# A change to a kernel

A Trainium2 kernel in raw Bass. Each change is traced through the code before it is run; then its result is given, and at the end why.

## The inputs

From the reference program:

~~~python
kernel_name = 'mk_gnn_preln_d1_gnn_r8_2806d4'
_drawn_inputs = setup_inputs
def setup_inputs(seed: int=0):
    np.random.seed(seed)
    _w = jnp.asarray
    def _rec_inputs():
        import jax
        import jax.numpy as jnp
        _gk = jax.random.key(seed)
        x = -0.000202 + 1 * jax.random.normal(jax.random.fold_in(_gk, 1), (12500, 64), jnp.float32)
        src = jax.random.randint(jax.random.fold_in(_gk, 2), (400000,), 0, 12500, jnp.int32)
        dst = jax.random.randint(jax.random.fold_in(_gk, 3), (400000,), 0, 12500, jnp.int32)
        _o = jnp.argsort(dst, stable=True)
        src = src[_o]
        dst = dst[_o]
        return (x, src, dst)
    x, src, dst = _rec_inputs()
    def _L0_gnn_setup():
        import jax, jax.numpy as jnp
        import numpy as np
        N_NODES = 12500
        N_EDGES = 200000
        IN_CH = 64
        OUT_CH = 64
        key = jax.random.key(seed)
        k1, k2, k3, k4 = jax.random.split(key, 4)
        x = jax.random.normal(k1, (N_NODES, IN_CH), dtype=jnp.float32)
        edge_index = jax.random.randint(k2, (2, N_EDGES), 0, N_NODES, dtype=jnp.int64)
        W1 = jax.random.normal(k3, (2 * IN_CH, OUT_CH), dtype=jnp.float32) * (1.0 / np.sqrt(2 * IN_CH))
        b1 = jnp.zeros((OUT_CH,), dtype=jnp.float32)
        W2 = jax.random.normal(k4, (OUT_CH, OUT_CH), dtype=jnp.float32) * (1.0 / np.sqrt(OUT_CH))
        b2 = jnp.zeros((OUT_CH,), dtype=jnp.float32)
        return {'x': x, 'edge_index': edge_index, 'W1': W1, 'b1': b1, 'W2': W2, 'b2': b2}
    _L0_gnn_all = _L0_gnn_setup()
    _L0_gnn_in = {k: v for k, v in _L0_gnn_all.items() if k in ('W1', 'b1', 'W2', 'b2')}
    del _L0_gnn_all
    return {'x': x, 'src': src, 'dst': dst, 'L0_gnn_W1': _L0_gnn_in['W1'], 'L0_gnn_b1': _L0_gnn_in['b1'], 'L0_gnn_W2': _L0_gnn_in['W2'], 'L0_gnn_b2': _L0_gnn_in['b2']}
def setup_inputs(seed=0):
    import zlib
    import numpy as np
    out = dict(_drawn_inputs(seed))
    spreads = {'L0_gnn_b1': (0.0, 0.1), 'L0_gnn_b2': (0.0, 0.1)}
    factors = {}
    for name, (base, spread) in spreads.items():
        noise = np.random.default_rng([zlib.crc32(name.encode()), seed]).standard_normal(out[name].shape)
        drawn = base * np.exp(spread * noise) if base else spread * noise
        out[name] = jnp.asarray(drawn.astype(out[name].dtype))
    for name, factor in factors.items():
        out[name] = (out[name] * factor).astype(out[name].dtype)
    return out
~~~

## The kernel

This version passes the check below. Parts that the changes do not touch are left out, as marked.

~~~python
from contextlib import ExitStack
import concourse.bass as bass
from concourse import mybir
F32 = mybir.dt.float32
BF16 = mybir.dt.bfloat16
FP16 = mybir.dt.float16
I32 = mybir.dt.int32
ALU = mybir.AluOpType
ACT = mybir.ActivationFunctionType
AX_X = mybir.AxisListType.X
FLT_MAX = 3.4028234663852886e38
EPS = 1e-5
P = 128
def edge_conv(nc, x, src, dst, W1, b1, W2, b2, out):
    N, C = x.shape
    E = src.shape[0]
    TILES = E // P
    CHUNK = 12
    RING = 26
    ITERS = TILES // (CHUNK * RING)
    CHUNKS = ITERS * RING
    TAIL = TILES - CHUNKS * CHUNK
    assert E == P * TILES and 0 < TAIL <= 8 and TAIL % 2 == 1
    W = CHUNK * C
    GROUP = 8
    GROUPS = (CHUNK + GROUP - 1) // GROUP
    NP = 125
    NJ = N // NP
    assert NP * NJ == N
    PIECES, PJ = 5, NJ // 5
    BLOCK = 320
    SAMPLES = E // BLOCK
    SCOLS = SAMPLES // NP
    assert SCOLS * NP == SAMPLES
    BLK_RING = 23
    BATCH = 10
    SEARCHES = NJ + 1
    AE_RING = 2
    KEEP = RING // 2
    SQUARES_AT, BLOCKS_AT = RING - 15, RING - 13
    assert RING % AE_RING == 0 and RING % 2 == 0 and BLK_RING * BLOCK <= 13 * W
    ZW, ZREP = 1250, 2
    ZEROS = TILES * C // (ZW * ZREP)
    OUT_OF_RANGE = float(1 << 22)
    OCTET = 8
    PAGES = -(-N // (OCTET * P))
    PARTS = 3
    QUARTER = 32
    assert N - (PAGES - 1) * OCTET * P <= OCTET * QUARTER and PARTS * QUARTER <= P
    KEYS_AHEAD, MATCH_AHEAD, PICK_AHEAD, CHOOSE_AHEAD = 4, 3, 2, 1
    FREE = 2
    GATHERED = CHUNK - 1
    PAGES_FIRST = PAGES // 2 + 1
    with ExitStack() as ctx:
        def sb(name, shape, dt=F32):
            return ctx.enter_context(nc.sbuf_tensor(name, shape, dt))
        def psum(name, shape, dt=F32):
            return ctx.enter_context(nc.psum_tensor(name, shape, dt))
        def sem(name):
            return ctx.enter_context(nc.semaphore(name))
        a_table = nc.dram_tensor("a_table", [N, C], F32).ap()
        b_table = nc.dram_tensor("b_table", [N, C], F32).ap()
        a_edges = nc.dram_tensor("a_edges", [E, C], F32).ap()
        states = nc.dram_tensor("states", [E, C], F32).ap()
        rows = sb("rows", [P, RING, W])
        a_fill = sb("a_fill", [P, AE_RING, W])
        state = sb("state", [P, 2, W])
        zt = sb("zt", [P, GROUPS, 512])
        src_idx = sb("src_idx", [P, RING, CHUNK], I32)
        same = sb("same", [P, TILES + CHUNK])
        keep = sb("keep", [P, KEEP, 2, CHUNK])
        dst_all = sb("dst_all", [P, TILES + 1], I32)
        shared = sb("shared", [P, PAGES * PARTS * OCTET * C // 2])
        xs = shared[:, 0:NJ * C].rearrange("p (j c) -> p j c", c=C)
        table = shared[:, :].bitcast(BF16).rearrange("p (g t w) -> p g t w", t=PARTS, w=OCTET * C)
        page = a_fill[:, :, :].rearrange("p s w -> p (s w)")[:, 0:2 * OCTET * C].rearrange(
            "p (s w) -> p s w", s=2)
        a_rows = sb("a_rows", [P, NJ, C])
        squares = rows[:, SQUARES_AT:SQUARES_AT + 2, :].rearrange("p s w -> p (s w)")[:, 0:PJ * C]
        ht = sb("ht", [P, 2, 256])
        blocks = rows[:, BLOCKS_AT:, :].rearrange("p s w -> p (s w)").bitcast(I32)[:, 0:BLK_RING * BLOCK].rearrange(
            "p (s k) -> p s k", k=BLOCK)
# ... lines 83 to 128 left out
        key_is = dst_all[:, 0:PAGES * P].bitcast(BF16).rearrange(
            "p (s g e) -> p s g e", s=2, e=P)
        behind = dst_all[:, PAGES * P:PAGES * P + P + OCTET * C + RING * OCTET]
        key_diag = behind[:, 0:P].bitcast(FP16).rearrange("p (s e) -> p s e", s=2)
        masked = behind[:, P:P + OCTET * C].bitcast(F32).rearrange(
# ... lines 134 to 167 left out
        ht_ps = sem("ht_ps")
        ht_ready = sem("ht_ready")
        ab_ps = sem("ab_ps")
        a_ready = sem("a_ready")
        b_ready = sem("b_ready")
        w1_ready = sem("w1_ready")
        b_stored = sem("b_stored")
        a_stored = sem("a_stored")
        scatter_ready = sem("scatter_ready")
        a_scattered = sem("a_scattered")
        lane_idx_ready = sem("lane_idx_ready")
        first_count = sem("first_count")
        fill_init = sem("fill_init")
        diag_ready = sem("diag_ready")
        caps_ps = sem("caps_ps")
        caps_ready = sem("caps_ready")
        same_ready = sem("same_ready")
        src_first = sem("src_first")
        chunk_open = sem("chunk_open")
        src_loaded = [sem(f"src_loaded{s}") for s in range(RING // 2)]
        gathered = [sem(f"gathered{s}") for s in range(RING)]
        a_loaded = [sem(f"a_loaded{s}") for s in range(AE_RING)]
        a_free = sem("a_free")
        keep_ready = sem("keep_ready")
        z_ready = sem("z_ready")
# ... lines 193 to 215 left out
        picked = sem("picked")
        chosen = sem("chosen")
        bits_split = sem("bits_split")
        bits_converted = sem("bits_converted")
# ... lines 220 to 222 left out
        out_nodes = out.rearrange("(p j) c -> p j c", p=NP)
        a_nodes = a_table.rearrange("(p j) c -> p j c", p=NP)
        b_nodes = b_table.rearrange("(p j) c -> p j c", p=NP)
        src_lanes = src.rearrange("(p t) -> p t", p=P)
        dst_lanes = dst.rearrange("(p t) -> p t", p=P)
        dst_blocks = dst.rearrange("(b k) -> b k", k=BLOCK)
        a_lanes = a_edges.rearrange("(p t) c -> p (t c)", p=P)
        state_lanes = states.rearrange("(p t) c -> p (t c)", p=P)
        def at(index, column):
            return bass.IndirectOffsetOnAxis(ap=index[:, column:column + 1], axis=0)
        def pairs(tiles):
            return [(k, min(2, tiles - k)) for k in range(0, tiles, 2)]
        def groups(tiles):
            return [(g, min(GROUP, tiles - g * GROUP)) for g in range((tiles + GROUP - 1) // GROUP)]
        block = ctx.enter_context(nc.Block())
        @block.sync
        def _(sp):
# ... lines 240 to 249 left out
            sp.dma_start(src_idx[:, :, :].rearrange("p r k -> p (r k)"),
                         src_lanes[:, 0:RING * CHUNK]).then_inc(src_first, 16)
            sp.dma_start(dst_all[:, 1:], dst_lanes).then_inc(dst_loaded, 16)
            zero_row = state[:, :, :].rearrange("p s w -> p (s w)")[:, 0:ZW].rearrange(
                "p (r w) -> p r w", r=1).to_broadcast((P, ZREP, ZW))
            sp.wait_ge(zero_row_set, 1)
            store_b = {9 + 2 * q: q for q in range(PIECES)}
            def clear(z, half, turn):
                if turn is not None:
                    sp.wait_ge(zeros_stored[half], turn)
                sp.dma_start(a_lanes[:, bass.ds(z * ZW * ZREP, ZW * ZREP)].rearrange("p (r w) -> p r w", w=ZW),
                             zero_row).then_inc(zeros_stored[half], 16)
            def load_page(g):
# ... lines 263 to 267 left out
                first_row = g * OCTET * P
                full = min(P, (N - first_row) // OCTET)
                part = b_table[first_row:first_row + full * OCTET, :].rearrange("(l e) c -> l (e c)", e=OCTET)
                rest = (N - first_row) % OCTET if full < P else 0
                for top in range(0, PARTS * QUARTER, QUARTER) if g == PAGES - 1 else (0,):
                    sp.dma_start(page[top:top + full, g % 2, :], part).then_inc(page_loaded[g % 2], 16)
                    if rest:
                        sp.dma_start(page[top + full:top + full + 1, g % 2, 0:rest * C],
                                     b_table[N - rest:N, :].rearrange("(o e) c -> o (e c)", o=1)
                                     ).then_inc(page_loaded[g % 2], 16)
            BUSY = 18
            for z in range(BUSY):
                clear(z, z % 2, 16 * (z // 2) if z >= 2 else None)
                if z in store_b:
                    q = store_b[z]
# ... lines 283 to 292 left out
            for k in range(RING // 2):
                sp.sem_inc(src_loaded[k], 32)
            for half in range(2):
                sp.wait_ge(zeros_stored[half], 16 * ZEROS // 2)
            sp.wait_ge(a_scattered, 16 * NJ)
            sp.wait_ge(page_part, PAGES * PARTS)
            sp.wait_ge(bits_split, KEYS_AHEAD)
            def load_a(c, k, tiles=CHUNK):
                sp.wait_ge(a_free, c + 1)
                sp.dma_start(a_fill[:, k % AE_RING, 0:tiles * C],
                             a_lanes[:, bass.ds(c * W, tiles * C)]).then_inc(a_loaded[k % AE_RING], 16)
            with sp.Fori(0, ITERS - 1) as i:
                for k in range(RING):
                    load_a(i * RING + k, k)
                    sp.wait_ge(gathered[k], (i + 1) * 16 * GATHERED)
                    sp.dma_start(src_idx[:, k, :], src_lanes[:, bass.ds((i * RING + RING + k) * CHUNK, CHUNK)]
                                 ).then_inc(src_loaded[k // 2], 16)
            for k in range(RING):
                load_a((ITERS - 1) * RING + k, k)
                if k == 0:
                    sp.wait_ge(gathered[0], ITERS * 16 * GATHERED)
                    sp.dma_start(src_idx[:, 0, 0:TAIL], src_lanes[:, CHUNKS * CHUNK:TILES]
                                 ).then_inc(src_loaded[0], 16)
                    sp.sem_inc(src_loaded[0], 16)
                    sp.sem_inc(src_loaded[1], 32)
            load_a(CHUNKS, RING, TAIL)
            sp.wait_ge(picked, CHUNKS + PICK_AHEAD + FREE)
            sp.wait_ge(head_stored, 16)
            sp.dma_start(xs[0:NP, :, :], x_nodes).then_inc(x_again, 16)
            for g in range(NJ // BATCH):
                sp.wait_ge(out_ready, g + 1)
                sp.dma_start(out_nodes[:, g * BATCH:(g + 1) * BATCH, :],
                             a_rows[0:NP, g * BATCH:(g + 1) * BATCH, :]).then_inc(out_stored, 16)
            sp.wait_ge(out_stored, 16 * (NJ // BATCH))
        @block.gpsimd
        def _(pool):
            nc.gpsimd.iota(rank_i[:, :], pattern=[[1, P + 1]], base=0, channel_multiplier=0).then_inc(pool_ranks, 1)
            nc.gpsimd.iota(page_i[:, :], pattern=[[P, PAGES]], base=0, channel_multiplier=1).then_inc(pool_ranks, 1)
            nc.gpsimd.iota(nid_i[0:NP, :], pattern=[[1, SEARCHES]], base=0, channel_multiplier=NJ).then_inc(pool_const, 1)
            nc.gpsimd.memset(ones[:, :], 1.0).then_inc(pool_step, 1)
            nc.gpsimd.memset(ident[:, :], 0.0).then_inc(pool_step, 1)
            nc.gpsimd.iota(lane_i[:, 0:1], pattern=[[0, 1]], base=-1, channel_multiplier=TILES).then_inc(pool_const, 1)
            pool.wait_ge(pool_step, 2)
            nc.gpsimd.affine_select(out=ident[:, :], in_=ident[:, :], compare_op=ALU.not_equal, fill=1.0, base=0,
                                    pattern=[[-1, P]], channel_multiplier=1).then_inc(pool_const, 1)
            def gather_chunk(slot, tiles=GATHERED):
                for t in range(tiles):
                    nc.gpsimd.indirect_dma_start(
                        out=rows[:, slot, t * C:(t + 1) * C], out_offset=None,
                        in_=b_table, in_offset=at(src_idx[:, slot, :], t)).then_inc(gathered[slot], 16)
            def search(a, b):
                for j in range(a, min(b, SEARCHES)):
                    if j >= BLK_RING:
                        pool.wait_ge(blk_used, j - BLK_RING + 1)
                    nc.gpsimd.indirect_dma_start(
                        out=blocks[0:NP, j % BLK_RING, :], out_offset=None,
                        in_=dst_blocks, in_offset=at(blk_idx[0:NP, :], j)).then_inc(blk_loaded[j % BLK_RING], 16)
            pool.wait_ge(blk_ready, 1)
            search(0, SEARCHES)
            pool.wait_ge(src_first, 16)
            pool.wait_ge(b_stored, 16 * PIECES)
            for c in range(RING - 1):
                if c == BLOCKS_AT:
                    pool.wait_ge(blk_used, SEARCHES)
                gather_chunk(c)
            pool.wait_ge(scatter_ready, 1)
            for half in range(2):
                pool.wait_ge(zeros_stored[half], 16 * ZEROS // 2)
            def scatter_a(a, b):
                for j in range(a, b):
                    nc.gpsimd.indirect_dma_start(
                        out=a_edges, out_offset=at(first_idx[0:NP, :], j), in_=a_rows[0:NP, j, :], in_offset=None,
                        bounds_check=E - 1, oob_is_err=False).then_inc(a_scattered, 16)
            scatter_a(0, BATCH)
            pool.wait_ge(lane_idx_ready, 1)
            pool.wait_ge(a_stored, 16)
            nc.gpsimd.indirect_dma_start(
                out=a_fill[:, AE_RING - 1, W - C:W], out_offset=None,
                in_=a_table, in_offset=at(dst_all[:, :], 1)).then_inc(fill_init, 16)
            scatter_a(BATCH, NJ)
            gather_chunk(RING - 1)
            with pool.Fori(1, ITERS) as i:
                for k in range(RING):
                    pool.wait_ge(z_turned, (i * RING + k - RING + 1) * GROUPS)
                    pool.wait_ge(src_loaded[k // 2], (i + 1) * 32)
                    pool.sem_inc(chunk_open, 1)
                    gather_chunk(k)
            pool.wait_ge(z_turned, (CHUNKS - RING + 1) * GROUPS)
            pool.wait_ge(src_loaded[0], (ITERS + 1) * 32)
            gather_chunk(0, TAIL)
            pool.wait_ge(state_stored[0], 16 * (CHUNKS // 2 + 2))
            pool.wait_ge(state_stored[1], 16 * (CHUNKS // 2 + 1))
            nc.gpsimd.indirect_dma_start(
                out=head[:, :], out_offset=None, in_=states, in_offset=at(lane_i, 1)).then_inc(head_loaded, 16)
            pool.wait_ge(head_ready, 1)
            nc.gpsimd.indirect_dma_start(
                out=states, out_offset=at(lane_i, 1), in_=head_new[:, :], in_offset=None).then_inc(head_stored, 16)
            pool.wait_ge(head_stored, 16)
            pool.wait_ge(maxima_preset, 1)
            for j in range(NJ):
                nc.gpsimd.indirect_dma_start(
                    out=a_rows[0:NP, j, :], out_offset=None, in_=states, in_offset=at(last_idx[0:NP, :], j),
                    bounds_check=E - 1, oob_is_err=False).then_inc(maxima[j // BATCH], 16)
        @block.scalar
        def _(act):
            act.dma_start(smp_i[0:NP, :], dst_blocks[:, 0:1].rearrange("(p m) o -> p (m o)", p=NP),
                          allow_slow_non_contiguous=True).then_inc(samples_loaded, 16)
            act.dma_start(dst_all[1:P, 0:1], dst_lanes[0:P - 1, TILES - 1:TILES],
                          allow_slow_non_contiguous=True).then_inc(dst_loaded, 16)
            for h in range(2):
# ... lines 403 to 405 left out
            def count_blocks(until):
                for j in range(counted[0], until):
                    act.wait_ge(blk_loaded[j % BLK_RING], 16 * (j // BLK_RING + 1))
                    if j >= 2:
                        act.wait_ge(blk_used, j - 1)
                    nc.scalar.activation(junk_act[0:NP, j % 2 * BLOCK:(j % 2 + 1) * BLOCK], blocks[0:NP, j % BLK_RING, :],
                                         ACT.Sign, scale=-1.0, bias=nid_half[0:NP, j:j + 1],
                                         accum_out=below[0:NP, j:j + 1]).then_inc(blk_used, 1)
                counted[0] = until
            def square(q):
                act.wait_ge(centred, q + 1)
                if q >= 1:
                    act.wait_ge(var_ready, q)
                nc.scalar.activation(squares[0:NP, :], xs[0:NP, q * PJ:(q + 1) * PJ, :].rearrange("p j c -> p (j c)"),
                                     ACT.Square).then_inc(squared, 1)
            def deviation(q):
                act.wait_ge(var_ready, q + 1)
                nc.scalar.activation(stat[0:NP, q, 3, :], stat[0:NP, q, 2, :], ACT.Sqrt, scale=1.0 / C,
                                     bias=eps[0:NP, :]).then_inc(sd_ready, 1)
            def evacuate(g):
                if g < NJ // 4:
                    act.wait_ge(ht_ps, g + 1)
                    if g >= 2:
                        act.wait_ge(ab_ps, g - 1)
                    nc.scalar.activation(ht[:, g % 2, 0:2 * NP], ps_t[:, g % 2, 0:2 * NP], ACT.Relu).then_inc(ht_ready, 1)
                if g >= 1:
                    act.wait_ge(a_ready, g)
                    nc.scalar.activation(xs[0:NP, 4 * (g - 1):4 * g, :],
                                         ps_m[0:NP, (g - 1) % 2, :].rearrange("p (j w) -> p j w", j=4)[:, :, C:2 * C],
                                         ACT.Copy).then_inc(b_ready, 1)
# ... lines 436 to 447 left out
            act.wait_ge(lane_idx_ready, 1)
            nc.scalar.activation(junk_act[:, 0:TILES], dst_all[:, 1:], ACT.Sign, scale=-1.0, bias=lane[:, 0:1],
                                 accum_out=lane[:, 1:2]).then_inc(first_count, 1)
            def flags(c, k, tiles=CHUNK):
                now = same[:, bass.ds(c * CHUNK, CHUNK)]
                nc.scalar.activation(keep[:, k % KEEP, 0, :], now, ACT.Relu)
                nc.scalar.activation(keep[:, k % KEEP, 1, :], now, ACT.Copy, scale=FLT_MAX).then_inc(keep_ready, 1)
            def spread_keys(c, k):
                act.wait_ge(bits_split, c + 1)
                act.wait_ge(octets_marked, c - 1 + FREE)
                nc.scalar.activation(key_octet[:, k % 2, :], key_bits[:, k % 2, :], ACT.Copy).then_inc(bits_converted, 1)
                act.wait_ge(bits_converted, c + 1)
                act.wait_ge(keys_turned, c - 1 + FREE)
                nc.scalar.activation(key_diag[:, k % 2, :], ident_h[:, :], ACT.Copy,
                                     scale=key_octet[:, k % 2, 0:1]).then_inc(keys_spread, 1)
            def mask(c, k):
                act.wait_ge(picked, c + 1 + FREE)
                act.wait_ge(octets_marked, c + 1 + FREE)
                act.wait_ge(chosen, c + FREE)
                for o in range(OCTET):
                    last = nc.scalar.activation(masked[:, o, :], ps_g[:, k % 2, o * C:(o + 1) * C], ACT.Copy,
                                                scale=octet_is[:, k % RING, o:o + 1])
                last.then_inc(octet_masked, 1)
            def step(c, k, tiles=CHUNK):
                if tiles == CHUNK:
                    flags(c + 1, k + 1)
                    spread_keys(c + KEYS_AHEAD, k + KEYS_AHEAD)
                for g, n in groups(tiles):
                    act.wait_ge(z_turned, c * GROUPS + g + 1)
                    full = n // 2 * P
                    last = nc.scalar.activation(zt[:, g, 0:full], ps_t[:, g, 0:full], ACT.Relu)
                    if n % 2:
                        last = nc.scalar.activation(zt[0:C, g, full:full + P], ps_t[0:C, g, full:full + P], ACT.Relu)
                    last.then_inc(relu_done, 1)
                if tiles == CHUNK:
                    mask(c + CHOOSE_AHEAD, k + CHOOSE_AHEAD)
                act.wait_ge(max_step, c * CHUNK + tiles + 1)
                act.dma_start(state_lanes[:, bass.ds(c * W, tiles * C)], state[:, k % 2, 0:tiles * C]
                              ).then_inc(state_stored[k % 2], 16)
            for g in range(PAGES):
# ... lines 488 to 491 left out
                if g == 0:
                    act.wait_ge(b_stored, 16 * PIECES)
                for t in range(PARTS):
                    if t >= 1:
                        act.wait_ge(page_left, 1 + g * (PARTS - 1) + t)
                    nc.scalar.activation(table[:, g, t, :], page[:, g % 2, :], ACT.Copy).then_inc(page_part, 1)
            act.wait_ge(page_part, PAGES * PARTS)
            for t in range(1, PARTS):
                quarter = slice(t * QUARTER, (t + 1) * QUARTER)
                nc.scalar.activation(table[quarter, PAGES - 1, 0, :], table[quarter, PAGES - 1, t, :],
                                     ACT.Copy).then_inc(table_ready, 1)
            act.wait_ge(same_ready, 1)
            flags(0, 0)
            for half in range(2):
                act.sem_inc(state_stored[half], 16)
            act.sem_inc(octet_masked, FREE)
            act.sem_inc(keys_spread, FREE)
            for c in range(-KEYS_AHEAD, 0):
                spread_keys(c + KEYS_AHEAD, c + KEYS_AHEAD)
            mask(0, 0)
            act.wait_ge(a_scattered, 16 * NJ)
            nc.scalar.activation(a_rows[0:NP, :, :], b2_rows[0:NP, :].rearrange("p (o c) -> p o c", o=1)
                                 .to_broadcast((NP, NJ, C)), ACT.Copy, scale=-1.0).then_inc(maxima_preset, 1)
            with act.Fori(0, ITERS) as i:
                for k in range(RING):
                    step(i * RING + k, k)
            step(CHUNKS, 0, TAIL)
            act.wait_ge(state_stored[0], 16 * (CHUNKS // 2 + 2))
            act.wait_ge(state_stored[1], 16 * (CHUNKS // 2 + 1))
        @block.tensor
        def _(pe):
            pe.wait_ge(samples_marked, 1)
# ... lines 524 to 529 left out
            def turn_h(g):
                if 4 * g % PJ == 0:
                    pe.wait_ge(h_ready, 4 * g // PJ + 1)
                if g >= 2:
                    pe.wait_ge(ht_ready, g - 1)
                for a in range(2):
                    last = nc.tensor.transpose(ps_t[:, g % 2, a * NP:(a + 1) * NP],
                                               xs[0:NP, 4 * g + 2 * a:4 * g + 2 * a + 2, :].rearrange("p j c -> p (j c)"),
                                               ident[0:NP, 0:NP])
                last.then_inc(ht_ps, 1)
            def products(g):
                pe.wait_ge(ht_ready, g + 1)
                if g >= 2:
                    pe.wait_ge(a_ready, g - 1)
                    pe.wait_ge(b_ready, g - 1)
                for a in range(2):
                    last = nc.tensor.matmul(ps_m[0:NP, g % 2, a * 2 * P:(a + 1) * 2 * P], ht[:, g % 2, a * NP:(a + 1) * NP],
                                            w1_diag[:, :, :, :].rearrange("p h w n -> p (h w n)"), start=True, stop=True)
                last.then_inc(ab_ps, 1)
# ... lines 549 to 563 left out
            def turn_keys(c, k):
                pe.wait_ge(keys_spread, c + 1 + FREE)
                pe.wait_ge(keys_matched, c - 1 + FREE)
                nc.tensor.matmul(ps_k[k % 2], ones_h[:, :], key_diag[:, k % 2, :], start=True, stop=True).then_inc(keys_turned, 1)
            def pick(c, k, pages):
                half = k % 2
                if pages[0] == 0:
                    pe.wait_ge(keys_matched, c + 1 + FREE)
                    pe.wait_ge(octet_masked, c - 1 + FREE)
                for g in pages:
                    for t in range(PARTS if g < PAGES - 1 else 1):
                        last = nc.tensor.matmul(ps_g[:, half, :], key_is[:, half, g, :], table[:, g, t, :],
                                                start=(g, t) == (0, 0), stop=g == PAGES - 1)
                if pages[-1] == PAGES - 1:
                    last.then_inc(picked, 1)
            def step(c, k, tiles=CHUNK):
                whole = tiles == CHUNK
                for g, n in groups(tiles):
                    pe.wait_ge(z_ready, c * GROUPS + g + 1)
                    for a, m in pairs(n):
                        t = g * GROUP + a
                        last = nc.tensor.transpose(ps_t[0:m * C, g, a * C:a * C + P],
                                                   rows[:, k, t * C:(t + m) * C], ident[:, :])
                    last.then_inc(z_turned, 1)
                if whole:
                    pick(c + PICK_AHEAD, k + PICK_AHEAD, range(PAGES_FIRST))
                for g, n in groups(tiles):
                    pe.wait_ge(relu_done, c * GROUPS + g + 1)
                    for a, m in pairs(n):
                        last = nc.tensor.matmul(ps_m[:, g, a * C:(a + m) * C], zt[0:m * C, g, a * C:a * C + P],
                                                w2_pair[0:m * C, 0:m * C], start=True, stop=True)
                    last.then_inc(messages, 1)
                if whole:
                    turn_keys(c + KEYS_AHEAD, k + KEYS_AHEAD)
                    pick(c + PICK_AHEAD, k + PICK_AHEAD, range(PAGES_FIRST, PAGES))
# ... lines 599 to 609 left out
            step(CHUNKS, 0, TAIL)
            pe.wait_ge(max_step, CHUNKS * CHUNK + TAIL + 1)
            nc.tensor.transpose(ps_s[0:C, P:2 * P], state[:, 0, (TAIL - 1) * C:TAIL * C], ident[:, :]).then_inc(last_turned, 1)
            pe.wait_ge(carry_ready, 1)
            nc.tensor.transpose(ps_s[:, 2 * P:2 * P + C], carry_cap[:, :], ident[0:C, 0:C]).then_inc(carry_turned, 1)
        @block.vector
        def _(dve):
            steps = [0]
            def link(instruction):
                steps[0] += 1
                instruction.then_inc(dve_step, 1)
                dve.wait_ge(dve_step, steps[0])
# ... lines 622 to 647 left out
            dve.wait_ge(pool_const, 3)
            nc.vector.tensor_scalar(nid_half[0:NP, :], nid_i[0:NP, :], -0.5, None, ALU.add).then_inc(consts_set, 1)
            dve.wait_ge(samples_counted, 1)
            link(nc.vector.tensor_scalar(blk[0:NP, :], ps_s[0:NP, 0:SEARCHES], -1.0, 0.0, ALU.add, ALU.max))
# ... lines 652 to 658 left out
            def piece(q):
                return xs[0:NP, q * PJ:(q + 1) * PJ, :]
            def spread(values):
                return values.rearrange("p (j o) -> p j o", o=1).to_broadcast((NP, PJ, C))
            def centre(q):
                dve.wait_ge(x_loaded[q], 16)
                s = stat[0:NP, q, :, :]
                link(nc.vector.tensor_reduce(s[:, 0, :], piece(q), AX_X, ALU.add))
                link(nc.vector.tensor_scalar(s[:, 1, :], s[:, 0, :], 1.0 / C, None, ALU.mult))
                nc.vector.tensor_tensor(piece(q), piece(q), spread(s[:, 1, :]), ALU.subtract).then_inc(centred, 1)
            def scale(q):
                s = stat[0:NP, q, :, :]
                dve.wait_ge(squared, q + 1)
                nc.vector.tensor_reduce(s[:, 2, :], squares[0:NP, :].rearrange("p (j c) -> p j c", c=C),
                                        AX_X, ALU.add).then_inc(var_ready, 1)
                dve.wait_ge(sd_ready, q + 1)
                link(nc.vector.reciprocal(s[:, 4, :], s[:, 3, :]))
                nc.vector.tensor_tensor(piece(q), piece(q), spread(s[:, 4, :]), ALU.mult).then_inc(h_ready, 1)
# ... lines 677 to 681 left out
            def lanes():
                dve.wait_ge(dst_loaded, 32)
                nc.vector.tensor_scalar(lane[:, 0:1], dst_all[:, 1:2], 0.5, None, ALU.add).then_inc(lane_idx_ready, 1)
                link(nc.vector.tensor_tensor(same[:, 0:TILES], dst_all[:, 1:], dst_all[:, 0:TILES], ALU.is_equal))
                link(nc.vector.tensor_tensor(lane[:, 2:3], dst_all[:, 1:2], dst_all[:, TILES:TILES + 1], ALU.is_equal))
                link(nc.vector.tensor_tensor(lane[:, 3:4], lane[:, 2:3], same[:, 0:1], ALU.mult))
                dve.wait_ge(pool_const, 3)
                nc.vector.tensor_scalar(diag[:, 0, :], ident[:, :], same[:, 0:1], None, ALU.mult)
                nc.vector.tensor_scalar(diag[:, 1, :], ident[:, :], lane[:, 3:4], None, ALU.mult).then_inc(diag_ready, 1)
                dve.wait_ge(diag_ready, 1)
                nc.vector.tensor_scalar(same[:, 0:TILES], same[:, 0:TILES], 2.0, -1.0, ALU.mult, ALU.add).then_inc(same_ready, 1)
                dve.wait_ge(caps_ps, 1)
                link(nc.vector.tensor_scalar(caps[:, :, :].rearrange("p f q -> p (f q)"), ps_s[0:C, 0:2 * P],
                                             2.0, -1.0, ALU.mult, ALU.add))
                link(nc.vector.tensor_scalar(caps[:, :, :], caps[:, :, :], FLT_MAX, None, ALU.mult))
            for g in range(NJ // 4):
                dve.wait_ge(ab_ps, g + 1)
                nc.vector.tensor_tensor(a_rows[0:NP, 4 * g:4 * g + 4, :],
                                        ps_m[0:NP, g % 2, :].rearrange("p (j w) -> p j w", j=4)[:, :, 0:C],
                                        b1_rows[0:NP, :].rearrange("p (o c) -> p o c", o=1).to_broadcast((NP, 4, C)),
                                        ALU.add).then_inc(a_ready, 1)
            lanes()
            dve.wait_ge(blk_used, SEARCHES)
            link(nc.vector.tensor_scalar(below[0:NP, :], below[0:NP, :], 0.5, BLOCK / 2.0, ALU.mult, ALU.add))
            link(nc.vector.scalar_tensor_tensor(first[0:NP, :], blk[0:NP, :], float(BLOCK), below[0:NP, :], ALU.mult, ALU.add))
            link(nc.vector.tensor_tensor(empty[0:NP, :], first[0:NP, 0:NJ], first[0:NP, 1:SEARCHES], ALU.is_equal))
            nc.vector.scalar_tensor_tensor(first_idx[0:NP, :], empty[0:NP, :], OUT_OF_RANGE, first[0:NP, 0:NJ],
                                           ALU.mult, ALU.add).then_inc(scatter_ready, 1)
            link(nc.vector.tensor_scalar(tmp_n[0:NP, :], first[0:NP, 1:SEARCHES], -1.0, 0.0, ALU.add, ALU.max))
            nc.vector.scalar_tensor_tensor(last_idx[0:NP, :], empty[0:NP, :], OUT_OF_RANGE, tmp_n[0:NP, :],
                                           ALU.mult, ALU.add)
            dve.wait_ge(first_count, 1)
            link(nc.vector.tensor_scalar(lane[:, 4:5], lane[:, 1:2], float(TILES), 0.5, ALU.add, ALU.mult))
            link(nc.vector.tensor_copy(lane[:, 5:6], lane_i[:, 0:1]))
            nc.vector.tensor_tensor(lane_i[:, 1:2], lane[:, 4:5], lane[:, 5:6], ALU.add).then_inc(caps_ready, 1)
            nc.vector.tensor_copy(ident_h[:, :], ident[:, :])
            link(nc.vector.tensor_copy(page_keys[:, :], page_i[:, :]))
            for t in range(1, PARTS):
                quarter = page_keys[t * QUARTER:(t + 1) * QUARTER, PAGES - 1:PAGES]
                nc.vector.tensor_scalar(quarter, quarter, -float(t * QUARTER), None, ALU.add)
            nc.vector.tensor_copy(octets[:, :], rank[:, 0:OCTET]).then_inc(picks_set, 1)
            for g in range(PAGES):
                for t in range(PARTS - 1):
                    dve.wait_ge(page_part, g * PARTS + t + 1)
                    nc.vector.tensor_tensor(page[:, g % 2, :], page[:, g % 2, :], table[:, g, t, :],
                                            ALU.subtract).then_inc(page_left, 1)
            for half in range(2):
                dve.wait_ge(zeros_stored[half], 16 * ZEROS // 2)
            nc.vector.memset(state[:, 1, W - C:W], -FLT_MAX).then_inc(a_free, AE_RING - 1)
            dve.wait_ge(fill_init, 16)
            dve.wait_ge(a_free, AE_RING - 1)
            dve.wait_ge(picks_set, 1)
            dve.sem_inc(max_step, 1)
            dve.sem_inc(octets_marked, FREE)
            dve.sem_inc(keys_matched, FREE)
            dve.sem_inc(chosen, FREE)
            dve.wait_ge(src_first, 16)
            def fill_ready(c, k, i):
                slot = k % AE_RING
                dve.wait_ge(a_loaded[slot], (i * (RING // AE_RING) + k // AE_RING + 1) * 16)
                dve.wait_ge(keep_ready, c + 1)
            def fill(c, k, t):
                slot = k % AE_RING
                if t == 0:
                    before = a_fill[:, (slot - 1) % AE_RING, W - C:W]
                else:
                    before = a_fill[:, slot, (t - 1) * C:t * C]
                    dve.wait_ge(fill_step, c * CHUNK + t)
                if t == 1:
                    dve.sem_inc(a_free, 1)
                here = a_fill[:, slot, t * C:(t + 1) * C]
                nc.vector.scalar_tensor_tensor(here, before, keep[:, k % KEEP, 0, t:t + 1], here,
                                               ALU.mult, ALU.add).then_inc(fill_step, 1)
            def add(c, k, i, tiles=CHUNK):
                dve.wait_ge(fill_step, (c + 1) * CHUNK)
                if tiles == CHUNK:
                    dve.wait_ge(gathered[k], (i + 1) * 16 * GATHERED)
                    dve.wait_ge(chosen, c + 1 + FREE)
                else:
                    dve.wait_ge(gathered[k], (ITERS * GATHERED + tiles) * 16)
                for g, n in groups(tiles):
                    part = slice(g * GROUP * C, (g * GROUP + n) * C)
                    nc.vector.tensor_tensor(rows[:, k, part], rows[:, k, part], a_fill[:, k % AE_RING, part],
                                            ALU.add).then_inc(z_ready, 1)
            def maximum(c, k, t):
                half = k % 2
                g, r = divmod(t, GROUP)
                if r == 0:
                    dve.wait_ge(messages, c * GROUPS + g + 1)
                if t == 0:
                    before = state[:, 1 - half, W - C:W]
                else:
                    before = state[:, half, (t - 1) * C:t * C]
                dve.wait_ge(max_step, c * CHUNK + t + 1)
                nc.vector.scalar_tensor_tensor(state[:, half, t * C:(t + 1) * C], before,
                                               keep[:, k % KEEP, 1, t:t + 1], ps_m[:, g, r * C:(r + 1) * C],
                                               ALU.min, ALU.max).then_inc(max_step, 1)
            def split_src(c, k, i):
                column = src_idx[:, k, CHUNK - 1:CHUNK]
                dve.wait_ge(src_loaded[k // 2], (i + 1) * 32)
                dve.wait_ge(keys_spread, c - 1 + FREE)
                nc.vector.tensor_scalar(key_bits[:, k % 2, 0:1], column, 3, None, ALU.logical_shift_right)
                nc.vector.tensor_scalar(key_bits[:, k % 2, 1:2], column, OCTET - 1, None,
                                        ALU.bitwise_and).then_inc(bits_split, 1)
            def mark_octets(c, k):
                dve.wait_ge(bits_converted, c + 1)
                nc.vector.tensor_scalar(octet_is[:, k, :], octets[:, :], key_octet[:, k % 2, 1:2], None,
                                        ALU.is_equal).then_inc(octets_marked, 1)
            def match_keys(c, k):
                half = k % 2
                dve.wait_ge(keys_turned, c + 1 + FREE)
                dve.wait_ge(picked, c - 1 + FREE)
                nc.vector.tensor_tensor(
                    key_is[:, half, :, :],
                    ps_k[half].rearrange("p (o e) -> p o e", o=1).to_broadcast((P, PAGES, P)),
                    page_keys[:, :].rearrange("p (g o) -> p g o", o=1).to_broadcast((P, PAGES, P)),
                    ALU.is_equal).then_inc(keys_matched, 1)
            def choose(c, k):
                dve.wait_ge(octet_masked, c + 1 + FREE)
                nc.vector.tensor_reduce(rows[:, k, W - C:W], masked[:, :, :].rearrange("p o c -> p c o"),
                                        AX_X, ALU.add).then_inc(chosen, 1)
            def prepare_picks(c, k, i, match=True):
                def ahead(chunks):
                    return c + chunks, (k + chunks) % RING
                split_src(*ahead(KEYS_AHEAD), i + (k + KEYS_AHEAD) // RING)
                if match:
                    match_keys(*ahead(MATCH_AHEAD))
                mark_octets(*ahead(KEYS_AHEAD))
            for c in range(-KEYS_AHEAD, 0):
                prepare_picks(c, c, 0, match=c >= -MATCH_AHEAD)
            choose(0, 0)
            LEAD = 2
            fill_ready(0, 0, 0)
            for t in range(CHUNK):
                fill(0, 0, t)
            with dve.Fori(0, ITERS) as i:
                for k in range(RING):
                    c = i * RING + k
                    add(c, k, i)
                    prepare_picks(c, k, i)
                    fill_ready(c + 1, (k + 1) % RING, i + (k + 1) // RING)
                    dve.wait_ge(state_stored[k % 2], (i * (RING // 2) + k // 2 + 1) * 16)
                    for t in range(CHUNK + LEAD):
                        if t == CHUNK - 2:
                            choose(c + CHOOSE_AHEAD, (k + CHOOSE_AHEAD) % RING)
                        if t < CHUNK:
                            fill(c + 1, (k + 1) % RING, t)
                        if t >= LEAD:
                            maximum(c, k, t - LEAD)
            add(CHUNKS, 0, ITERS, TAIL)
            dve.wait_ge(state_stored[0], (ITERS * (RING // 2) + 1) * 16)
            for t in range(TAIL):
                maximum(CHUNKS, 0, t)
            dve.wait_ge(last_turned, 1)
            nc.vector.memset(carry[:, 0:1], -FLT_MAX)
            link(nc.vector.tensor_tensor_scan(carry[:, 1:P], caps[:, 1, 0:P - 1], ps_s[0:C, P:2 * P - 1], -FLT_MAX,
                                              ALU.min, ALU.max))
            nc.vector.tensor_tensor(carry_cap[:, :], carry[:, :], caps[:, 0, :], ALU.min).then_inc(carry_ready, 1)
            dve.wait_ge(carry_turned, 1)
            dve.wait_ge(head_loaded, 16)
            nc.vector.tensor_tensor(head_new[:, :], head[:, :], ps_s[:, 2 * P:2 * P + C], ALU.max).then_inc(head_ready, 1)
            dve.wait_ge(x_again, 16)
            for g in range(NJ // BATCH):
                dve.wait_ge(maxima[g], 16 * BATCH)
                part = a_rows[0:NP, g * BATCH:(g + 1) * BATCH, :]
                link(nc.vector.tensor_tensor(part, part, b2_rows[0:NP, :].rearrange("p (o c) -> p o c", o=1)
                                             .to_broadcast((NP, BATCH, C)), ALU.add))
                nc.vector.tensor_tensor(part, part, xs[0:NP, g * BATCH:(g + 1) * BATCH, :], ALU.add).then_inc(out_ready, 1)
_INS = ["x", "src", "dst", "L0_gnn_W1", "L0_gnn_b1", "L0_gnn_W2", "L0_gnn_b2"]
def kernel(**inputs):
# ... lines 852 to 857 left out
    for name in _INS:
        a = _np.ascontiguousarray(inputs[name])
        arrays[f"in_{name}_dram"] = a
        args.append(nc.dram_tensor(f"in_{name}_dram", a.shape, _mybir.dt.from_np(a.dtype), kind="ExternalInput").ap())
    shape = arrays["in_x_dram"].shape
    args.append(nc.dram_tensor("out_dram", shape, _mybir.dt.float32, kind="ExternalOutput").ap())
# ... lines 864 to 867 left out
~~~

## The check

Each version is built for the chip and then run in the instruction-level simulator with its race detector on. The run must end, and the outputs must be finite and agree with the reference within bounds. A version can fail by a data race, a semaphore race, a deadlock, NaN or inf, wrong values, a read of memory that it has not written, or a refusal by the build. The simulator fills memory that was never written with NaN and refuses most reads of bytes that still belong to an earlier tile.

## Change 1, to the kernel above

~~~diff
--- before.py
+++ after.py
@@ -47,9 +47,10 @@
     PARTS = 3
     QUARTER = 32
     assert N - (PAGES - 1) * OCTET * P <= OCTET * QUARTER and PARTS * QUARTER <= P
-    KEYS_AHEAD, MATCH_AHEAD, PICK_AHEAD, CHOOSE_AHEAD = 4, 3, 2, 1
+    KEYS_AHEAD, MATCH_AHEAD, PICK_AHEAD, CHOOSE_AHEAD = 5, 4, 3, 2
     FREE = 2
     GATHERED = CHUNK - 1
+    FILL_AHEAD = 3
     PAGES_FIRST = PAGES // 2 + 1
     with ExitStack() as ctx:
         def sb(name, shape, dt=F32):
@@ -67,7 +68,7 @@
         state = sb("state", [P, 2, W])
         zt = sb("zt", [P, GROUPS, 512])
         src_idx = sb("src_idx", [P, RING, CHUNK], I32)
-        same = sb("same", [P, TILES + CHUNK])
+        same = sb("same", [P, TILES + (FILL_AHEAD + 1) * CHUNK])
         keep = sb("keep", [P, KEEP, 2, CHUNK])
         dst_all = sb("dst_all", [P, TILES + 1], I32)
         shared = sb("shared", [P, PAGES * PARTS * OCTET * C // 2])
@@ -314,8 +315,10 @@
                     sp.dma_start(src_idx[:, 0, 0:TAIL], src_lanes[:, CHUNKS * CHUNK:TILES]
                                  ).then_inc(src_loaded[0], 16)
                     sp.sem_inc(src_loaded[0], 16)
-                    sp.sem_inc(src_loaded[1], 32)
+                    for ahead in range(1, -(-KEYS_AHEAD // 2)):
+                        sp.sem_inc(src_loaded[ahead], 32)
             load_a(CHUNKS, RING, TAIL)
+            sp.sem_inc(a_loaded[(CHUNKS + 1) % AE_RING], 16)
             sp.wait_ge(picked, CHUNKS + PICK_AHEAD + FREE)
             sp.wait_ge(head_stored, 16)
             sp.dma_start(xs[0:NP, :, :], x_nodes).then_inc(x_again, 16)
@@ -470,7 +473,7 @@
                 last.then_inc(octet_masked, 1)
             def step(c, k, tiles=CHUNK):
                 if tiles == CHUNK:
-                    flags(c + 1, k + 1)
+                    flags(c + FILL_AHEAD, k + FILL_AHEAD)
                     spread_keys(c + KEYS_AHEAD, k + KEYS_AHEAD)
                 for g, n in groups(tiles):
                     act.wait_ge(z_turned, c * GROUPS + g + 1)
@@ -501,14 +504,16 @@
                 nc.scalar.activation(table[quarter, PAGES - 1, 0, :], table[quarter, PAGES - 1, t, :],
                                      ACT.Copy).then_inc(table_ready, 1)
             act.wait_ge(same_ready, 1)
-            flags(0, 0)
+            for c in range(FILL_AHEAD):
+                flags(c, c)
             for half in range(2):
                 act.sem_inc(state_stored[half], 16)
             act.sem_inc(octet_masked, FREE)
             act.sem_inc(keys_spread, FREE)
             for c in range(-KEYS_AHEAD, 0):
                 spread_keys(c + KEYS_AHEAD, c + KEYS_AHEAD)
-            mask(0, 0)
+            for c in range(CHOOSE_AHEAD):
+                mask(c, c)
             act.wait_ge(a_scattered, 16 * NJ)
             nc.scalar.activation(a_rows[0:NP, :, :], b2_rows[0:NP, :].rearrange("p (o c) -> p o c", o=1)
                                  .to_broadcast((NP, NJ, C)), ACT.Copy, scale=-1.0).then_inc(maxima_preset, 1)
@@ -752,14 +757,12 @@
                 here = a_fill[:, slot, t * C:(t + 1) * C]
                 nc.vector.scalar_tensor_tensor(here, before, keep[:, k % KEEP, 0, t:t + 1], here,
                                                ALU.mult, ALU.add).then_inc(fill_step, 1)
-            def add(c, k, i, tiles=CHUNK):
+            def add(c, k, i, full):
                 dve.wait_ge(fill_step, (c + 1) * CHUNK)
-                if tiles == CHUNK:
-                    dve.wait_ge(gathered[k], (i + 1) * 16 * GATHERED)
-                    dve.wait_ge(chosen, c + 1 + FREE)
-                else:
-                    dve.wait_ge(gathered[k], (ITERS * GATHERED + tiles) * 16)
-                for g, n in groups(tiles):
+                dve.wait_ge(gathered[k], (i * GATHERED + TAIL) * 16)
+                dve.wait_ge(gathered[k], (full + 1) * 16 * GATHERED)
+                dve.wait_ge(chosen, c + 1 + FREE)
+                for g, n in groups(CHUNK):
                     part = slice(g * GROUP * C, (g * GROUP + n) * C)
                     nc.vector.tensor_tensor(rows[:, k, part], rows[:, k, part], a_fill[:, k % AE_RING, part],
                                             ALU.add).then_inc(z_ready, 1)
@@ -809,26 +812,33 @@
                 mark_octets(*ahead(KEYS_AHEAD))
             for c in range(-KEYS_AHEAD, 0):
                 prepare_picks(c, c, 0, match=c >= -MATCH_AHEAD)
+            LEAD = 2
+            def fill_all(c):
+                fill_ready(c, c, 0)
+                for t in range(CHUNK):
+                    fill(c, c, t)
             choose(0, 0)
-            LEAD = 2
-            fill_ready(0, 0, 0)
-            for t in range(CHUNK):
-                fill(0, 0, t)
+            fill_all(0)
+            add(0, 0, 0, 0)
+            choose(1, 1)
+            fill_all(1)
             with dve.Fori(0, ITERS) as i:
                 for k in range(RING):
                     c = i * RING + k
-                    add(c, k, i)
+                    if k + 1 < RING:
+                        add(c + 1, k + 1, i, i)
+                    else:
+                        add(c + 1, 0, i + 1, (i + 1) % ITERS)
                     prepare_picks(c, k, i)
-                    fill_ready(c + 1, (k + 1) % RING, i + (k + 1) // RING)
+                    fill_ready(c + 2, (k + 2) % RING, i + (k + 2) // RING)
                     dve.wait_ge(state_stored[k % 2], (i * (RING // 2) + k // 2 + 1) * 16)
                     for t in range(CHUNK + LEAD):
                         if t == CHUNK - 2:
                             choose(c + CHOOSE_AHEAD, (k + CHOOSE_AHEAD) % RING)
                         if t < CHUNK:
-                            fill(c + 1, (k + 1) % RING, t)
+                            fill(c + 2, (k + 2) % RING, t)
                         if t >= LEAD:
                             maximum(c, k, t - LEAD)
-            add(CHUNKS, 0, ITERS, TAIL)
             dve.wait_ge(state_stored[0], (ITERS * (RING // 2) + 1) * 16)
             for t in range(TAIL):
                 maximum(CHUNKS, 0, t)
~~~

### Trace

1. The hunks in order.
 - Lookaheads become 5, 4, 3, 2, and `FILL_AHEAD = 3` is new.
 - `same` grows from TILES+12 to TILES+48 columns.
 - SP: `src_loaded[1]` and `[2]` get bulk increments of 32, and `a_loaded[1]` gets 16 at the end.
 - ACT: `flags(c + FILL_AHEAD)` in `step`, three flags up front, `mask(0)` and `mask(1)` in the prologue.
 - DVE: `add` gains a wait on `gathered[k]` at `(i * GATHERED + TAIL) * 16` and always covers 12 tiles.
 - DVE prologue and loop: fill runs two chunks ahead and add one; the tail add is folded into the loop.

2. Constants: TILES = 3125, ITERS = 10, CHUNKS = 260, TAIL = 5, KEEP = 13, GATHERED = 11. `same` grows by 144 bytes per partition, which is small.

3. Are `same` and `keep` covered? The last `flags` is chunk 262, columns 3144 to 3155, inside 3173. Nothing printed writes columns from 3125 on. The old code already read 3125 to 3131, so that initialiser is in left-out lines, and its new width cannot be decided here. In `keep`, flags(c+3) overwrites the slot of chunk c-10. ACT step c-1 waited for `max_step` of chunk c-1, so its readers are done. `keep_ready` ends at 3+260 = 263, and fill(261) needs 262. Closed except for the unseen initialiser.

4. Does the pick prologue deadlock? DVE does split 0..4, match 0..3 and mark 0..4. match(3) needs `picked` >= 4, hence pick(1), which needs `octet_masked` >= 2, the initial FREE. On ACT, spread(4) needs `keys_turned` >= 5 and `octets_marked` >= 5, that is turn(2) and mark(2), both earlier. mask(0) needs `chosen` >= 2 and mask(1) needs 3, from choose(0). choose(1) needs `octet_masked` >= 4, from mask(1). PE's prologue is left out; if it follows the constants, no cycle appears.

5. Does the early add let PE overwrite `ps_m` under `maximum(c)`? z_ready for c+1 now comes before maximum(c). PE's matmul for c+1 waits for `relu_done` of c+1. ACT issues that only after `act.wait_ge(max_step, c * CHUNK + tiles + 1)`, all twelve maxima of c. Transposes of c+1 into `ps_t` follow PE's own wait on `relu_done` of c. Closed by those waits.

6. Is `a_fill` reused too early? load_a(c+1) needs `a_free` >= c+2, given after fill(c, 0) completes. add(c-1) precedes fill(c) on DVE: fill(0), add(0), fill(1), add(1), fill(2). The queue is strict FIFO by the Trainium skill's VectorE facts, and the explicit wait on `fill_step` follows the add. The order of the old code is retained. For chunk 261, `a_loaded[1]` must reach 131*16: 130 loads plus the new 16. That increment comes after load_a(260), which needs `a_free` >= 261, hence fill(259, t=1), which had already waited for 130*16. This wait is clean.

7. Is the tail add right? add(260, 0, 10, 0) waits for (110+5)*16 = 1840, the full total of slot 0, and `chosen` >= 263, which choose(260) gives in iteration 258. It writes tiles 5 to 11 of slot 0 as well, but the tail transposes read only tiles 0 to 4. `z_ready` reaches 522, and the tail step waits for 521. Harmless.

8. What does the first new wait mean on ordinary chunks? For add(0) it is `gathered[0]` >= 80, while eleven indirect DMAs put 176 on that semaphore. For k = 5, i = 4 it is (44+5)*16 = 784 out of 880. Which increments make the value 80? The Trainium skill's DMA page says that the engines of a DMA finish independently and that an intermediate value does not tell which bytes have landed when DMAs in flight share a semaphore. So increments from any of the eleven can meet this wait. The data is protected, since `(full + 1) * 16 * GATHERED` follows before the read, but the wait itself can be met by different increments. Every other printed wait on a DMA semaphore is at the full count of what is outstanding.

9. Are the bulk increments on `src_loaded` ordered? `range(1, -(-5 // 2))` gives 1 and 2. Final values are 32+288+32 = 352 = 11*32, enough for split_src(261..264). The totals are right; the timing is the question.
 SP performs them at k == 0 of the last round, after load_a(234) and `gathered[0]` >= 1760. load_a(234) needs `a_free` >= 235, given in fill(233, t=1), DVE iteration 231. That iteration has already done split_src(236), slot 2, which waited for `src_loaded[1]` >= 320. So index 1 is known to hold its DMAs before the increment.

10. The same for `src_loaded[2]`, slots 4 and 5. Before the loads of SP iteration i = 8 it holds 32+8*32 = 288; those two DMAs bring it to 320. Their first waiters are split_src(238) on DVE, in iteration 233, and Pool's gather of chunk 238, both for 10*32 = 320. At SP's increment only iteration 231 up to fill(233) is guaranteed, and Pool is only known to have issued the gather of chunk 234. Neither waiter has run by necessity, and SP itself never waits for those loads. So 288 + `sp.sem_inc(src_loaded[ahead], 32)` = 320 can meet the waits as well as the two DMAs can. The old lookahead of 4 touched only slots 0 to 3 and did not need index 2. In real time the loads were issued more than twenty chunks earlier, so values would likely be right, but nothing orders the increment with the wait. Passing it early would also leave the reads of `src_idx` slots 4 and 5 unordered with their loads.

11. Weighing. Deadlock, PSUM reuse and tail arithmetic close. The width of the initialiser of `same` remains unseen. Two semaphore faults stand: the partial-count wait on `gathered[k]`, met as early as add(0), and the unordered bulk increment on `src_loaded[2]` in the last round. Both are waits that different increments can meet. The forecast is a semaphore race, with the possible data race on `src_idx` ranked behind it.

Verdict before the run: it fails with a semaphore race (chance of passing: 14 in 100).

### Result

The version failed with a semaphore race.

~~~text
SemaphoreRace: DVE (I-10595) waits for semaphore $209 gathered25 >= 80, which can be met by Pool (I-2234) (incremented it to 16), Pool (I-2237) (incremented it to 32), Pool (I-2240) (incremented it to 48), Pool (I-2243) (incremented it to 64), Pool (I-2246) (incremented it to 80) and also by Pool (I-2252) (incremented it to 112), Pool (I-2255) (incremented it to 128), Pool (I-2258) (incremented it to 144), Pool (I-2261) (incremented it to 160), Pool (I-2264) (incremented it to 176): on hardware the wait may pass after either.
~~~

## Trying a fix

Step 8 found it: gathered25 >= 80 is `(i * GATHERED + TAIL) * 16` at i = 0, against eleven Pool increments totalling 176. This repair uses full-count waits, so Pool pads the tail to 176. Step 10's early increment of `src_loaded[2]` is moved too.

~~~diff
--- before.py
+++ after.py
@@ -316,5 +316,6 @@
                                  ).then_inc(src_loaded[0], 16)
                     sp.sem_inc(src_loaded[0], 16)
-                    for ahead in range(1, -(-KEYS_AHEAD // 2)):
+                for ahead in range(1, -(-KEYS_AHEAD // 2)):
+                    if k == 2 * (ahead - 1):
                         sp.sem_inc(src_loaded[ahead], 32)
             load_a(CHUNKS, RING, TAIL)
@@ -384,4 +385,5 @@
             pool.wait_ge(src_loaded[0], (ITERS + 1) * 32)
             gather_chunk(0, TAIL)
+            pool.sem_inc(gathered[0], (GATHERED - TAIL) * 16)
             pool.wait_ge(state_stored[0], 16 * (CHUNKS // 2 + 2))
             pool.wait_ge(state_stored[1], 16 * (CHUNKS // 2 + 1))
@@ -758,8 +760,7 @@
                 nc.vector.scalar_tensor_tensor(here, before, keep[:, k % KEEP, 0, t:t + 1], here,
                                                ALU.mult, ALU.add).then_inc(fill_step, 1)
-            def add(c, k, i, full):
+            def add(c, k, i):
                 dve.wait_ge(fill_step, (c + 1) * CHUNK)
-                dve.wait_ge(gathered[k], (i * GATHERED + TAIL) * 16)
-                dve.wait_ge(gathered[k], (full + 1) * 16 * GATHERED)
+                dve.wait_ge(gathered[k], (i + 1) * 16 * GATHERED)
                 dve.wait_ge(chosen, c + 1 + FREE)
                 for g, n in groups(CHUNK):
@@ -820,5 +821,5 @@
             choose(0, 0)
             fill_all(0)
-            add(0, 0, 0, 0)
+            add(0, 0, 0)
             choose(1, 1)
             fill_all(1)
@@ -826,8 +827,5 @@
                 for k in range(RING):
                     c = i * RING + k
-                    if k + 1 < RING:
-                        add(c + 1, k + 1, i, i)
-                    else:
-                        add(c + 1, 0, i + 1, (i + 1) % ITERS)
+                    add(c + 1, (k + 1) % RING, i + (k + 1) // RING)
                     prepare_picks(c, k, i)
                     fill_ready(c + 2, (k + 2) % RING, i + (k + 2) // RING)
~~~

Every wait in `add` now counts all increments: the tail needs 1760 + 80 + 96 = 1936, and Pool supplies the 96 after both waits at 1760. SP increments `src_loaded[2]` at k = 2, after load_a(236), hence after split_src(238) has counted 320; split_src(264) still gets 352 without a cycle. The unseen initialiser of `same` remains the main risk, since a narrower write would leave unwritten columns. A pass is likelier than not. Chance of passing: 77 in 100.

The patched version stopped with an error in the simulator.

~~~text
RuntimeError: Attempt to update semaphore #184 gathered0 but it's being used by a software dma
~~~

### A second try, on top of the first

The first try's patch fell short: its cause is not contradicted, but its padding was refused. The message names gathered0, which is `gathered[0]`. Its counts come from Pool's indirect DMAs, which are software DMAs, and the patch added `pool.sem_inc(gathered[0], (GATHERED - TAIL) * 16)`, a direct update of that semaphore by 96. The other padded DMA semaphores, `src_loaded`, `a_loaded` and `state_stored`, count DMAs issued from SP or ACT. A repair must bring the tail's 80 to 176 by gathers alone. `gather_chunk(0)` issues eleven: columns 0 to 4 of `src_idx` slot 0 hold the tail, and columns 5 to 10 still hold chunk 234's valid sources. They write tiles 5 to 10 of `rows` slot 0, which the tail's transposes never read, after PE has turned chunk 234.

~~~diff
--- before.py
+++ after.py
@@ -384,6 +384,5 @@
             pool.wait_ge(z_turned, (CHUNKS - RING + 1) * GROUPS)
             pool.wait_ge(src_loaded[0], (ITERS + 1) * 32)
-            gather_chunk(0, TAIL)
-            pool.sem_inc(gathered[0], (GATHERED - TAIL) * 16)
+            gather_chunk(0)
             pool.wait_ge(state_stored[0], 16 * (CHUNKS // 2 + 2))
             pool.wait_ge(state_stored[1], 16 * (CHUNKS // 2 + 1))
~~~

The tail round now adds eleven gathers of 16, so 1760 + 176 = 1936 meets the uniform full-count wait in `add` without a direct increment. The extra indices were loaded for chunk 234 and are not overwritten, and `choose` alone writes tile 11, so no write overlaps. The initialiser of `same`, in left-out lines, and any race in the last round that the stop hid remain the risks; a pass is likelier than not. Chance of passing: 80 in 100.

The patched version passed the check.

The pass bears out the full-count wait; a chip run was not made. The patch cures the fault for the check, at the price of six extra gathers in the tail. The increment "moved too" was not tested alone; it was already ordered, so not "early". "must bring" is too strong: a separate semaphore would do. "`choose` alone writes tile 11" is false: `add` writes it as well, later.

## Why change 1 failed

The rule is the one in step 8, from the Trainium skill's DMA page: an intermediate value of a DMA semaphore does not tell which bytes have landed. Before the change, `tiles == CHUNK` chose one full count per case, so no ordinary chunk met the tail's threshold. In the failing version the data on a chip looks safe: the full-count wait still precedes the ordinary read, and the tail's 1840 is complete.

On a chip. Only the checker objects to this; by the code and the pages no harm to the result on a chip follows (not run).

The trace in hindsight. Step 8 decided it, with 80 against 176 and the data safe behind the second wait. Its claim that any of the eleven can meet the wait of add(0) is false, as is step 11's "met as early as add(0)": SP waits for the scatters, issued after the gathers of slots 0 to 24, before any `load_a`. Each scatter counts on all 16 engines, and an engine's semaphore write lands only after its earlier writes, so slot 0's 176 is there before add(0). Slot 25 is gathered after the scatters, and the message names it.

Step 10's "nothing orders the increment with the wait" is false, and so is its claim that 288 and the 32 can meet the waits; "SP itself never waits for those loads" holds only of a direct wait. `load_a(234)` waits for fill(233), which waited for `a_loaded[1]` of chunk 233. SP issued that load after the slot 4 and 5 loads, all on 16 engines, so by the same ordering 320 was reached before the increment. An increment ordered after those that a wait counted is safe, so step 11's second semaphore fault falls, and its possible data race on `src_idx` with it. The patched version moved that line, so its pass does not test it.

Steps 3 and 4 rested partly on left-out lines. The patch touches none of those, so the pass of the patched version speaks for both.

To carry over. When a special tail wait is merged into a shared path, evaluate its threshold on ordinary rounds: a count below what the DMAs in flight will add is ambiguous even if a full wait follows, unless the increments it does not count are ordered after the wait or after those it counts. Before naming the first victim, trace whether a later DMA's completion already orders the earlier ones.
